# A change to a kernel

A Trainium2 kernel in raw Bass. Each change is traced through the code before it is run; then its result is given, and at the end why.

## The inputs

From the reference program:

~~~python
kernel_name = 'mk_xattn_ffn_d1_seqx_r4_a8d2b6'
~~~

The reference program's inputs, by name, type and shape:

~~~text
x: float32 [16, 256, 256]
ctx_1024: float32 [16, 77, 256]
L0_xattn_w_q: float32 [256, 256]
L0_xattn_b_q: float32 [256]
L0_xattn_w_k: float32 [256, 256]
L0_xattn_b_k: float32 [256]
L0_xattn_w_v: float32 [256, 256]
L0_xattn_b_v: float32 [256]
L0_xattn_w_o: float32 [256, 256]
L0_xattn_b_o: float32 [256]
L0_ffn_router_w: float32 [256, 8]
L0_ffn_gate_w: float32 [8, 256, 1024]
L0_ffn_up_w: float32 [8, 256, 1024]
L0_ffn_down_w: float32 [8, 1024, 256]
~~~

## The kernel

This version passes the check below. Parts that the changes do not touch are left out, as marked.

~~~python
from contextlib import ExitStack
import numpy as np
import concourse.bass as bass
from concourse import mybir
from concourse.alu_op_type import AluOpType as ALU
F32 = mybir.dt.float32
F16 = mybir.dt.float16
I32 = mybir.dt.int32
U32 = mybir.dt.uint32
ACT = mybir.ActivationFunctionType
AX = mybir.AxisListType
P = 128
B, S, D = 16, 256, 256
KS = 77
H, DK = 16, 16
E, F = 8, 1024
T = B * S
KC = D // P
NT = S // P
FC = F // P
VW = DK + 1
SIDES = 2
PAIRS = H // SIDES
QUARTERS = P // (SIDES * DK)
BLOCK = SIDES * DK
PACKED = 3 * BLOCK
FULL = PACKED + H
PAIR_UNITS = ((0, 3), (3, 6), (6, 8))
UNITS = NT * len(PAIR_UNITS)
PACKS = 3 * 16
EPS = 1e-5
WS = 32.0
S_SCALE = 1.0 / (WS * WS * 4.0)
H_DOWN = 1.0 / 256.0
TS = 256
TILE = P
LEAST = 4
PAD = LEAST * TILE
TILES = 2 * T // TILE + LEAST * E
REGION = T + PAD
RW = D + E + 1
WCOLS = 3 * KC * F
PIECE = 512
PIECES = WCOLS // PIECE
EARLY_FROM, EARLY_TO = 3, 6
PIECES_AT = (0, 2, 4, 6, 8, 10, 12)
PREPARING = 3
STEPS = 2
FS = FC // STEPS
RSQRT_SEED = 0x5F3759DF
LN_STEPS = 1 + 3 + 9 + 1
ROUTE = 3
STAGES = 6
CONSTANTS = 11
SCATTER = 2 * NT * 16
class At:
    def __init__(self, plus, reg=None, times=0):
        self.plus, self.reg, self.times = plus, reg, times
    def __add__(self, n):
        return At(self.plus + n, self.reg, self.times)
    def __sub__(self, n):
        return self + (-n)
    def value(self, per, k=0):
        n = per * self.plus + k
        return n if self.reg is None else self.reg * (per * self.times) + n
def after(eng, sem, value):
    if not isinstance(value, int) or value > 0:
        eng.wait_ge(sem, value)
def apart(eng, passed):
    eng.sem_inc(passed, 1)
def build(nc, x, ctx_t, w_q, b_q, w_k, b_k, w_v, b_v, w_o, b_o, router_w, gate_w, up_w, down_w, out):
    rows_dram = nc.dram_tensor("expert_rows", (E * REGION, RW), F32, kind="Internal").ap()
    q_dram = nc.dram_tensor("packed_queries", (P, 2, KC * S), F16, kind="Internal").ap()
    k_dram = nc.dram_tensor("packed_keys", (P, 2, KC * SIDES * KS), F16, kind="Internal").ap()
    x_tiles = x.rearrange("(b t p) d -> b p t d", t=NT, p=P)
    out_tiles = out[0:T, :].rearrange("(b t p) d -> b p t d", t=NT, p=P)
    with ExitStack() as stack:
        def sb(name, shape, dt=F32):
            return stack.enter_context(nc.sbuf_tensor(name, shape, dt))
        def bank(name):
            return stack.enter_context(nc.psum_tensor(name, [P, 512], F32))
        def sem(name):
            return stack.enter_context(nc.semaphore(name))
        ident = sb("ident", [P, P])
        ident16 = sb("ident16", [P, P], F16)
        before = sb("before", [P, P], F16)
# ... lines 87 to 113 left out
        xin = sb("xin", [P, NT, D])
        xn = sb("xn", [P, NT, D])
# ... lines 116 to 142 left out
        x2 = sb("x2", [P, 2, NT, D])
        x2n = sb("x2n", [P, NT, D])
        x2t = sb("x2t", [P, KC, 2, S], F16)
        rows = sb("rows", [P, 2, NT, RW])
# ... lines 147 to 203 left out
        x_in = sem("x_in")
        xres_in = sem("xres_in")
        cx_in = sem("cx_in")
        xn_ready = sem("xn_ready")
        xt_turned = sem("xt_turned")
# ... lines 209 to 211 left out
        q_hi_ready = sem("q_hi_ready")
        q_lo_ready = sem("q_lo_ready")
# ... lines 214 to 244 left out
        x2_ready = sem("x2_ready")
        x_summed = sem("x_summed")
        x2_summed = sem("x2_summed")
# ... lines 248 to 259 left out
        expl_ready = sem("expl_ready")
        both_ready = sem("both_ready")
        ranks_made = sem("ranks_made")
        cw_ready = sem("cw_ready")
        slots_ready = sem("slots_ready")
        row_ready = sem("row_ready")
        scattered = sem("scattered")
        x2_out = sem("x2_out")
        counted = sem("counted")
        tables_ready = sem("tables_ready")
        pad_out = sem("pad_out")
        raw_in = sem("raw_in")
        raw_free = sem("raw_free")
# ... lines 273 to 287 left out
        def load_expert(eng, e):
            for m, w in enumerate((gate_w, up_w)):
                eng.dma_start(e_stage[:, m * KC * F:(m + 1) * KC * F].rearrange("p (c f) -> p c f", c=KC),
                              w[bass.ds(e, 1), :, :].rearrange("a (c p) f -> p (a c) f", p=P)).then_inc(e_in, 16)
            eng.dma_start(e_stage[:, 2 * KC * F:].rearrange("p (c d) -> p c d", c=FC),
                          down_w[bass.ds(e, 1), :, :].rearrange("a (c p) d -> p (a c) d", p=P)).then_inc(e_in, 16)
        def batches(eng, body, in_between=None):
            for first in range(STAGES):
                body(*[At(first - stage) if first >= stage else None for stage in range(STAGES)])
            with eng.Fori(0, (B - STAGES) // 2) as k:
                for odd in range(2):
                    body(*[At(STAGES + odd - stage, k, 2) for stage in range(STAGES)])
            if in_between:
                in_between()
            for first in range(B, B + STAGES - 1):
                body(*[At(first - stage) if first - stage < B else None for stage in range(STAGES)])
        def early_pieces(n):
            per = PIECES // (EARLY_TO - EARLY_FROM)
            if n and n.reg is None and EARLY_FROM <= n.plus < EARLY_TO:
                return range((n.plus - EARLY_FROM) * per, (n.plus - EARLY_FROM + 1) * per)
            return ()
# ... lines 309 to 320 left out
        def _(sp):
# ... lines 322 to 332 left out
            load_expert(sp, 0)
            def load_x(j):
                after(sp, xn_ready, j.value(NT))
                sp.dma_start(xin[:], x_tiles[bass.ds(j.value(1), 1)].rearrange("a p t d -> p (a t) d")).then_inc(x_in, 16)
            def load_cx(j):
                after(sp, cx_lo_ready, j.value(1))
                sp.dma_start(cx[:], ctx_t[bass.ds(j.value(1), 1)].rearrange("a (c p) k -> p (a c) k", p=P)).then_inc(cx_in, 16)
            def store_k(j):
                after(sp, k_sided, j.value(SIDES, SIDES))
                apart(sp, passed)
                after(sp, k_packed, j.value(PACKS))
                sp.dma_start(k_dram, k_sides[:].rearrange("p l m a k -> p l (m a k)")).then_inc(k_stored, 16)
            def store_q(j, part, ready):
                after(sp, ready, j.value(KC, KC))
                apart(sp, passed)
                after(sp, q_packed, j.value(PACKS))
                sp.dma_start(q_dram[:, part, :], q_parts[:, part].rearrange("p m s -> p (m s)")).then_inc(q_stored[part], 16)
            def pack_max(j):
                after(sp, max_t_ready, j.value(1, 1))
                apart(sp, passed)
                after(sp, st_made, j.value(PAIRS, -PAIRS))
                sp.dma_start(q_pack[PACKED:FULL, j.plus % 2, :, :],
                             max_t[:].unsqueeze(1).broadcast_to([H, PAIRS, S])).then_inc(max_packed, 16)
# ... lines 356 to 371 left out
            def store_c(j):
                after(sp, x2_ready, j.value(1, 1))
                sp.dma_start(out_tiles[bass.ds(j.value(1), 1)].rearrange("a p t d -> p (a t) d"), x2[:, j.plus % 2]).then_inc(x2_out, 16)
            def load_c(j):
                after(sp, x2_ready, j.value(1))
                sp.dma_start(xres[:], x_tiles[bass.ds(j.value(1), 1)].rearrange("a p t d -> p (a t) d")).then_inc(xres_in, 16)
            def body(i, loads=True):
                n, a, c = [i - back if i.reg is not None or 0 <= i.plus - back < B else None for back in (0, 1, 3)]
                if n:
                    store_k(n)
                    if loads:
                        load_cx(n + 1)
                        load_x(n + 1)
                if c:
                    store_c(c)
                    if c.reg is not None or c.plus + 1 < B:
                        load_c(c + 1)
                if n:
                    store_q(n, 0, q_hi_ready)
                    store_q(n, 1, q_lo_ready)
                if a:
                    pack_max(a)
                if n:
                    pack_k(n)
                    pack_q(n)
            for first in range(4):
                body(At(first))
            with sp.Fori(0, (B - 6) // 2) as k:
                for odd in range(2):
                    body(At(4 + odd, k, 2))
            for first in range(B - 2, B + 3):
                body(At(first), first + 1 < B)
            def pad_expert(e):
                at = sp.value_load(pad_i[0:1, e:e + 1], min_val=0, max_val=E * REGION - PAD)
                sp.dma_start(rows_dram[bass.ds(at, PAD), :].rearrange("(s p) w -> p s w", p=P),
                             pads[:]).then_inc(pad_out, 16)
            sp.wait_ge(tables_ready, 3)
            sp.wait_ge(const_ready, CONSTANTS)
            pad_expert(0)
            sp.wait_ge(scattered, SCATTER * B)
            sp.wait_ge(pad_out, 16)
            sp.dma_start(raw[:], rows_dram[0:TILE, :]).then_inc(raw_in, 16)
            first = 0
            for e in range(E):
                n = tile_count(sp, e)
                if e + 1 < E:
# ... lines 418 to 435 left out
        def _(pe):
            def three(dst, a_hi, a_lo, b_hi, b_lo, chunks, ends=True):
                for c in range(chunks):
                    pe.matmul(dst, a_hi(c), b_hi(c), start=c == 0, stop=False)
                    pe.matmul(dst, a_hi(c), b_lo(c), start=False, stop=False)
                    mm = pe.matmul(dst, a_lo(c), b_hi(c), start=False, stop=ends and c == chunks - 1)
                return mm
            def turn_x(j):
                after(pe, xn_ready, j.value(NT, NT))
                after(pe, kv_full, j.value(KC, KC))
                for t in range(NT):
                    for c in range(KC):
                        mm = pe.transpose(ps_a[:, c * S + t * P:c * S + (t + 1) * P], xn[:, t, c * P:(c + 1) * P], ident[:])
                mm.then_inc(xt_turned, 1)
            def project_k(j):
                par = j.plus % 2
                after(pe, cx_lo_ready, j.value(1, 1))
                after(pe, v_ready, j.value(1))
                for m in range(KC):
                    mm = three(ps_a[:, m * KS:(m + 1) * KS],
                               lambda c: w_hi[:, 1, c, m * P:(m + 1) * P], lambda c: w_lo[:, 1, c, m * P:(m + 1) * P],
                               lambda c: cx_hi[:, par, c, :], lambda c: cx_lo[:, par, c, :], KC)
                mm.then_inc(kv_made, 1)
            def project_v(j):
                par = j.plus % 2
                after(pe, q_lo_ready, j.value(KC, KC))
                three(ps_a[0:KS, D:2 * D],
                      lambda c: cx_hi[:, par, c, :], lambda c: cx_lo[:, par, c, :],
                      lambda c: w_hi[:, 2, c, :], lambda c: w_lo[:, 2, c, :], KC).then_inc(v_made, 1)
            def project_q(j):
                after(pe, xt_lo_ready, j.value(1, 1))
                for m in range(KC):
                    mm = three(ps_a[:, m * S:(m + 1) * S],
                               lambda c: w_hi[:, 0, c, m * P:(m + 1) * P], lambda c: w_lo[:, 0, c, m * P:(m + 1) * P],
                               lambda c: xt_hi[:, c, :], lambda c: xt_lo[:, c, :], KC)
                mm.then_inc(q_made, 1)
            def score(j, u):
                par = j.plus % 2
                t, (first, end) = unit_pairs(u)
                if u == 0:
                    after(pe, q_packed, j.value(PACKS, PACKS))
                    after(pe, k_packed, j.value(PACKS, PACKS))
                    after(pe, max_t_ready, j.value(1))
                else:
                    after(pe, max_ready, j.value(UNITS, u))
                for pair in range(first, end):
                    at = (pair - first) * SIDES * KS
                    mm = pe.matmul(ps_score[:, at:at + SIDES * KS].rearrange("p (a k) -> p a k", a=SIDES),
                                   q_pack[0:PACKED, par, pair, t * P:(t + 1) * P], k_pack[0:PACKED, par, pair, :, :],
                                   start=True, stop=True)
                mm.then_inc(s_made, 1)
            def turn_max(j):
                after(pe, max16_ready, j.value(1, 1))
                for t in range(NT):
                    mm = pe.transpose(ps_max[:, t * P:(t + 1) * P], max16[:, t, :], ident16[:])
                mm.then_inc(max_turned, 1)
            def score_t(j, pair):
                par = j.plus % 2
                if pair == 0:
                    after(pe, max_packed, j.value(16, 16))
                after(pe, exp_ready, j.value(PAIRS, pair - 1))
                for side in range(SIDES):
                    mm = pe.matmul(ps_scores_t[pair % 2][0:KS, side * S:(side + 1) * S], k_pack[0:FULL, par, pair, side, :],
                                   q_pack[0:FULL, par, pair, :], start=True, stop=True)
                mm.then_inc(st_made, 1)
            def weigh_values(j, pair):
                par = j.plus % 2
                if pair == 0:
                    after(pe, v_ready, j.value(1, 1))
                    after(pe, att_ready, j.value(NT))
                after(pe, exp_ready, j.value(PAIRS, pair + 1))
                for side, h in enumerate(heads_of(pair)):
                    for t in range(NT):
                        mm = pe.matmul(ps_att[t][:, h * VW:(h + 1) * VW],
                                       probs_t[:, pair, side * S + t * P:side * S + (t + 1) * P],
                                       v_own[:, par, h, :], start=True, stop=True)
                mm.then_inc(pv_made, 1)
            def turn_att(j):
                after(pe, att_ready, j.value(NT, NT))
                after(pe, x2_ready, j.value(1))
                for t in range(NT):
                    for c in range(KC):
                        mm = pe.transpose(ps_c[:, c * S + t * P:c * S + (t + 1) * P], att[:, t, c * P:(c + 1) * P], ident[:])
                mm.then_inc(at_turned, 1)
            def project_o(j):
# ... lines 521 to 528 left out
                mm.then_inc(o_made, 1)
            def turn_x2(r, par):
                after(pe, row_ready, r.value(3, 3))
                after(pe, slot_taken, r.value(2))
# ... lines 533 to 538 left out
                mm.then_inc(x2_turned, 1)
            def router(r):
                after(pe, x2t_ready, r.value(1, 1))
                for t in range(NT):
                    mm = three(ps_logits[:, t, :],
                               lambda c: x2t[:, c, 0, t * P:(t + 1) * P], lambda c: x2t[:, c, 1, t * P:(t + 1) * P],
                               lambda c: r_hi[:, c, :], lambda c: r_lo[:, c, :], KC)
                mm.then_inc(logits_made, 1)
            def ranks(r):
                after(pe, both_ready, r.value(1, 1))
                pe.matmul(ps_ranks[0], before[:], both16[:, 0, :], start=True, stop=True)
                pe.matmul(ps_ranks[1], before[:], both16[:, 1, :], start=True, stop=False)
                pe.matmul(ps_ranks[1], ones16[:], both16[:, 0, :], start=False, stop=True)
                pe.matmul(ps_ranks[2], ones16[:], both16[:, 0, :], start=True, stop=False)
                pe.matmul(ps_ranks[2], ones16[:], both16[:, 1, :], start=False, stop=True).then_inc(ranks_made, 1)
            pe.wait_ge(const_ready, CONSTANTS)
            pe.wait_ge(w_lo_ready, 5)
            pe.wait_ge(bo_ready, 6)
            pe.wait_ge(v_clear, 1)
            three(ps_c[0:1, 0:D], lambda c: bv_hi[:, c:c + 1], lambda c: bv_lo[:, c:c + 1],
                  lambda c: w_hi[:, 3, c, :], lambda c: w_lo[:, 3, c, :], KC).then_inc(bv_turned, 1)
            def body(n, a, b, c, r, z):
                if c:
                    weigh_values(c, 7)
                if a:
                    project_v(a)
                if b:
                    score_t(b, 0)
                    score_t(b, 1)
                if n:
                    project_k(n)
                if c:
                    turn_att(c)
                if b:
                    weigh_values(b, 0)
                if a:
                    score(a, 0)
                if b:
                    score_t(b, 2)
                    weigh_values(b, 1)
                if a:
                    score(a, 1)
                if c:
                    project_o(c)
                if b:
                    score_t(b, 3)
                    weigh_values(b, 2)
                if a:
                    score(a, 2)
                if n:
                    turn_x(n)
                if b:
                    score_t(b, 4)
                    weigh_values(b, 3)
                if a:
                    score(a, 3)
                if b:
                    score_t(b, 5)
                if a:
                    score(a, 4)
                if b:
                    weigh_values(b, 4)
                if z:
                    ranks(z)
                if n:
                    project_q(n)
                if r:
                    turn_x2(r, r.plus % 2)
                if b:
                    score_t(b, 6)
                    weigh_values(b, 5)
                if a:
                    score(a, 5)
                if r:
                    router(r)
                if b:
                    score_t(b, 7)
                    weigh_values(b, 6)
                if a:
                    turn_max(a)
            batches(pe, body)
            def turn_rows(g):
                pe.wait_ge(raw_in, g * 16 + 16)
                parts = raw[:, 0:D].bitcast(F16)
                for c in range(KC):
                    for l in range(2):
                        mm = pe.transpose(ps_xt[:, c, l, :], parts[:, l * D + c * P:l * D + (c + 1) * P], ident16[:])
                mm.then_inc(xg_turned, 1)
            def gate_up(g, parity, s):
# ... lines 628 to 636 left out
                mm.then_inc(gu_made, 1)
            def down(g, parity, s, back=0):
                pe.wait_ge(h_lo_ready, g * STEPS + (s + 1 - back * STEPS))
                if s == 0:
                    after(pe, y_ready, g)
# ... lines 642 to 673 left out
        def _(act):
# ... lines 675 to 680 left out
            def split_x(j):
                after(act, xt_turned, j.value(1, 1))
                after(act, q_made, j.value(1))
                act.activation(xt_hi[:].rearrange("p c s -> p (c s)"), ps_a[:], ACT.Copy).then_inc(xt_hi_ready, 1)
            def split_q(j):
                after(act, q_made, j.value(1, 1))
                after(act, q_stored[0], j.value(16))
                for m in range(KC):
                    act.activation(q_parts[:, 0, m, :], ps_a[:, m * S:(m + 1) * S], ACT.Identity,
                                   bias=bq32[:, m:m + 1]).then_inc(q_hi_ready, 1)
            def full_k(j):
                after(act, kv_made, j.value(1, 1))
                after(act, k_part, j.value(2))
                for m in range(KC):
                    act.activation(k_full[:, m, :], ps_a[:, m * KS:(m + 1) * KS], ACT.Identity,
                                   bias=bk32[:, m:m + 1]).then_inc(kv_full, 1)
            def full_v(j):
                after(act, v_made, j.value(1, 1))
                after(act, pv_made, j.value(PAIRS, -PAIRS))
                act.activation(v_own[:, j.plus % 2, :, 0:DK], ps_a[0:KS, D:2 * D].rearrange("k (h w) -> k h w", w=DK),
                               ACT.Copy).then_inc(v_ready, 1)
            def exponentials(j, pair):
                after(act, st_made, j.value(PAIRS, pair + 1))
                after(act, pv_made, j.value(PAIRS, pair + 1 - PAIRS))
                act.activation(probs_t[:, pair, :], ps_scores_t[pair % 2][0:KS, :], ACT.Exp,
                               scale=S_SCALE).then_inc(exp_ready, 1)
            def copy_max(j):
                after(act, max_turned, j.value(1, 1))
                after(act, max_packed, j.value(16))
                act.activation(max_t[:], ps_max, ACT.Copy).then_inc(max_t_ready, 1)
            def split_att(j):
                after(act, at_turned, j.value(1, 1))
                after(act, o_made, j.value(1))
                act.activation(at_hi[:].rearrange("p c s -> p (c s)"), ps_c[:], ACT.Copy).then_inc(at_hi_ready, 1)
            def copy_x2(r):
                after(act, x2_turned, r.value(1, 1))
                act.activation(x2t[:].rearrange("p c l s -> p (c l s)"), ps_x2t[:].rearrange("p c l s -> p (c l s)"),
                               ACT.Copy).then_inc(x2t_ready, 1)
            def split_weights(e, parity, n):
                cols = slice(n * PIECE, (n + 1) * PIECE)
                act.activation(e_hi[:, parity, cols], e_stage[:, cols], ACT.Copy, scale=WS).then_inc(e_hi_ready, 1)
            def split_early(pieces):
                act.wait_ge(e_in, 48)
                for n in pieces:
                    split_weights(0, 0, n)
            def router_exp(r):
                after(act, shift_ready, r.value(1, 1))
                for t in range(NT):
                    act.activation(expl[:, t, :], expl[:, t, :], ACT.Exp, scale=1.0 / WS,
                                   accum_out=prob_sum[:, t:t + 1]).then_inc(expl_ready, 1)
            def norm(j, which, src, dst, used, per, ready, m):
                after(act, ln, m.value(LN_STEPS, LN_STEPS))
                after(act, used, j.value(per))
                for t in range(NT):
                    at = which * NT + t
                    act.activation(dst[:, t, :], src[:, t, :], ACT.Identity, bias=ln_bias[:, at:at + 1],
                                   scale=ln_rstd[:, at:at + 1]).then_inc(ready, 1)
            def body(n, a, b, c, r, z):
                m = n or (r and r + 4)
                if a:
                    full_v(a)
                if b:
                    exponentials(b, 0)
                if n:
                    full_k(n)
                if c:
                    split_att(c)
                if b:
                    exponentials(b, 1)
                    exponentials(b, 2)
                if n:
                    norm(n, 0, xin, xn, xt_turned, 1, xn_ready, m)
                if b:
                    exponentials(b, 3)
                if r:
                    norm(r, 1, x2[:, r.plus % 2], x2n, row_ready, 3, x2n_ready, m)
                if n:
                    split_x(n)
                if b:
                    exponentials(b, 4)
                if z:
                    router_exp(z)
                if b:
                    exponentials(b, 5)
                if n:
                    split_q(n)
                if r:
                    copy_x2(r)
                if b:
                    exponentials(b, 6)
                    exponentials(b, 7)
                if a:
                    copy_max(a)
                if early_pieces(n):
                    split_early(early_pieces(n))
            def load_next():
                act.wait_ge(e_lo_ready, PIECES)
                load_expert(act, 1)
            batches(act, body, load_next)
            def silu_step(g, s):
                act.wait_ge(gu_made, g * STEPS + (s + 1))
# ... lines 782 to 806 left out
        def _(dve):
# ... lines 808 to 817 left out
            for full, scaled in ((bq, bq32), (bk, bk32)):
                dve.tensor_scalar(scaled[:], full[:], WS, None, ALU.mult).then_inc(bias_ready, 1)
            dve.memset(ln_mv[:], 0.0).then_inc(bias_ready, 1)
            dve.wait_ge(const_ready, CONSTANTS)
# ... lines 822 to 824 left out
            dve.memset(row_ones[:], WS).then_inc(bo_ready, 1)
            dve.tensor_scalar(bo_wide[:], bo[:], WS, None, ALU.mult).then_inc(bo_ready, 1)
            dve.tensor_scalar(bv32[:], bv[:], WS, None, ALU.mult).then_inc(bo_ready, 1)
            dve.wait_ge(bo_ready, 4)
# ... lines 829 to 841 left out
            def sum_x(j, which, src, come, per, ready):
                after(dve, come, j.value(per, per))
                for t in range(NT):
                    ins = dve.bn_stats(ln_stats[:, which * NT + t, :], src[:, t, :])
                ins.then_inc(ready, 1)
            def statistics(m, n, c):
                cols = slice(0 if n else NT, 2 * NT if c else NT)
                var, tmp, rstd, bias, mv = ln_var[:, cols], ln_tmp[:, cols], ln_rstd[:, cols], ln_bias[:, cols], ln_mv[:, cols, :]
                done = 0
                def step(ins):
                    nonlocal done
                    ins.then_inc(ln, 1)
                    done += 1
                def settle():
                    after(dve, ln, m.value(LN_STEPS, done))
                if n:
                    after(dve, x_summed, n.value(1, 1))
                if c:
                    after(dve, x2_summed, c.value(1, 1))
                apart(dve, passed)
                for at in range(2 * NT)[cols]:
                    ins = dve.bn_aggr(ln_mv[:, at, :], ln_stats[:, at, :])
                step(ins)
                yield
                settle()
                step(dve.tensor_scalar(var, mv[:, :, 1], EPS, None, ALU.add))
                yield
                settle()
                step(dve.tensor_scalar(tmp.bitcast(I32), var.bitcast(I32), 1, None, ALU.logical_shift_right))
                yield
                settle()
                if n:
                    after(dve, xn_ready, n.value(NT))
                if c:
                    after(dve, x2n_ready, c.value(NT))
                step(dve.tensor_scalar(rstd.bitcast(I32), tmp.bitcast(I32), -1.0, float(RSQRT_SEED), ALU.mult, ALU.add))
                for _ in range(3):
                    yield
                    settle()
                    step(dve.tensor_tensor(tmp, rstd, rstd, ALU.mult))
                    yield
                    settle()
                    step(dve.scalar_tensor_tensor(tmp, tmp, -0.5, var, ALU.mult, ALU.mult))
                    yield
                    settle()
                    step(dve.scalar_tensor_tensor(rstd, tmp, 1.5, rstd, ALU.add, ALU.mult))
                yield
                settle()
                step(dve.scalar_tensor_tensor(bias, mv[:, :, 0], -1.0, rstd, ALU.mult, ALU.mult))
                assert done == LN_STEPS
            def low_x(j):
                after(dve, xt_hi_ready, j.value(1, 1))
                dve.tensor_tensor(xt_lo[:].rearrange("p c s -> p (c s)"), ps_a[:], xt_hi[:].rearrange("p c s -> p (c s)"),
                                  ALU.subtract).then_inc(xt_lo_ready, 1)
            def low_q(j):
                after(dve, q_hi_ready, j.value(KC, KC))
                after(dve, q_stored[1], j.value(16))
                for m in range(KC):
                    dve.scalar_tensor_tensor(q_parts[:, 1, m, :], ps_a[:, m * S:(m + 1) * S], bq32[:, m:m + 1],
                                             q_parts[:, 0, m, :], ALU.add, ALU.subtract).then_inc(q_lo_ready, 1)
            def maximum(j, u):
                t, (first, end) = unit_pairs(u)
                after(dve, s_made, j.value(UNITS, u + 1))
                dve.tensor_reduce(row_max[:, t, first * SIDES:end * SIDES],
                                  ps_score[:, 0:(end - first) * SIDES * KS].rearrange("p (h k) -> p h k", k=KS),
                                  AX.X, ALU.max).then_inc(max_ready, 1)
            def shrink_max(j):
                after(dve, max_ready, j.value(UNITS, UNITS))
                after(dve, max_turned, j.value(1))
                dve.tensor_scalar(max16[:], row_max[:], S_SCALE, None, ALU.mult).then_inc(max16_ready, 1)
            def normalize(i, t, between):
                heads = ps_att[t][:, 0:H * VW].rearrange("p (h w) -> p h w", h=H)
                after(dve, pv_made, i.value(PAIRS, PAIRS))
                dve.reciprocal(inv_sum[:, t, :], heads[:, :, DK]).then_inc(inv_ready, 1)
                between()
                after(dve, inv_ready, i.value(NT, t + 1))
                after(dve, at_turned, i.value(1))
                dve.tensor_tensor(att[:, t, :].rearrange("p (h w) -> p h w", h=H), heads[:, :, 0:DK],
                                  twos(inv_sum[:, t, :]).broadcast_to([P, H, DK]), ALU.mult).then_inc(att_ready, 1)
            def low_att(j):
                after(dve, at_hi_ready, j.value(1, 1))
                dve.tensor_tensor(at_lo[:].rearrange("p c s -> p (c s)"), ps_c[:], at_hi[:].rearrange("p c s -> p (c s)"),
                                  ALU.subtract).then_inc(at_lo_ready, 1)
            def residual(j):
# ... lines 926 to 929 left out
                dve.scalar_tensor_tensor(x2[:, j.plus % 2].rearrange("p t d -> p (t d)"), ps_c[:], 1.0 / (WS * WS),
                                         xres[:].rearrange("p t d -> p (t d)"), ALU.mult, ALU.add).then_inc(x2_ready, 1)
            def wide(ap):
                return ap.unsqueeze(2).broadcast_to([P, NT, E])
            def route_top(r):
                done = 0
                def step(ins):
                    nonlocal done
                    ins.then_inc(route, 1)
                    done += 1
                def settle():
                    after(dve, route, r.value(ROUTE, done))
                after(dve, logits_made, r.value(1, 1))
                apart(dve, passed)
                for t in range(NT):
                    ins = dve.max(top[:, t, :], ps_logits[:, t, :])
                step(ins)
                yield
                settle()
                after(dve, cw_ready, r.value(1))
                dve.tensor_tensor(expl[:], ps_logits, wide(top[:, :, 0]), ALU.subtract).then_inc(shift_ready, 1)
                apart(dve, passed)
                for t in range(NT):
                    ins = dve.max_index(top_at[:, t, :], top[:, t, :], ps_logits[:, t, :])
                step(ins)
                yield
                settle()
                after(dve, slots_ready, r.value(1))
                step(dve.tensor_tensor(pick[:], expert_f[:].unsqueeze(1).unsqueeze(2).broadcast_to([P, NT, 2, E]),
                                       top_at[:, :, 0:2].unsqueeze(3).broadcast_to([P, NT, 2, E]), ALU.is_equal))
                yield
                settle()
                dve.tensor_tensor(both16[:], pick[:, :, 0, :], pick[:, :, 1, :], ALU.add).then_inc(both_ready, 1)
            def invert_sums(r):
                after(dve, expl_ready, r.value(NT, NT))
                after(dve, cw_ready, r.value(1))
                dve.reciprocal(prob_inv[:], prob_sum[:]).then_inc(inverted, 1)
            def take_slots(r):
                after(dve, ranks_made, r.value(1, 1))
                after(dve, slots_ready, r.value(1))
                dve.tensor_tensor(slot[:], ps_rank_pair, next_row[:].unsqueeze(1).broadcast_to([P, NT, E]), ALU.add).then_inc(slot_taken, 1)
                after(dve, slot_taken, r.value(2, 1))
                dve.tensor_tensor(next_row[:], ps_ranks[NT], next_row[:], ALU.add).then_inc(slot_taken, 1)
            def low_weights(e, parity, n):
                cols = slice(n * PIECE, (n + 1) * PIECE)
                dve.wait_ge(e_hi_ready, e * PIECES + (n + 1))
                dve.scalar_tensor_tensor(e_lo[:, parity, cols], e_stage[:, cols], WS, e_hi[:, parity, cols],
                                         ALU.mult, ALU.subtract).then_inc(e_lo_ready, 1)
            def low_early(pieces):
                for n in pieces:
                    low_weights(0, 0, n)
            def body(n, a, b, c, r, z):
                m = n or (r and r + 4)
                under_way = []
                def between():
                    for chain in under_way:
                        next(chain, None)
                def run(stage, *args):
                    stage(*args)
                    between()
                def start(chain):
                    under_way.append(chain)
                def complete():
                    while under_way:
                        under_way[:] = [chain for chain in under_way if next(chain, False) is None]
                if c and c.reg is None and c.plus == 0:
                    whole_bias()
                if n:
                    sum_x(n, 0, xin[:], x_in, 16, x_summed)
                if m:
                    start(statistics(m, n, r))
                    between()
                if c:
                    run(normalize, c, 0, between)
                    run(normalize, c, 1, between)
                between()
                if a:
                    run(maximum, a, 0)
                between()
                if c:
                    run(low_att, c)
                between()
                if a:
                    run(maximum, a, 1)
                complete()
                if z:
                    start(route_top(z))
                    between()
                if a:
                    run(maximum, a, 2)
                if c:
                    run(residual, c)
                    run(sum_x, c, 1, x2[:, c.plus % 2], x2_ready, 1, x2_summed)
                complete()
                if a:
                    maximum(a, 3)
                if n:
                    low_x(n)
                if a:
                    maximum(a, 4)
                if z:
                    take_slots(z)
                    invert_sums(z)
                if a:
                    maximum(a, 5)
                    shrink_max(a)
                if n:
                    low_q(n)
                if early_pieces(n):
                    low_early(early_pieces(n))
            batches(dve, body)
            dve.wait_ge(slots_ready, B)
            done = 0
            def step(ins):
                nonlocal done
                ins.then_inc(counted, 1)
# ... lines 1046 to 1052 left out
            dve.tensor_copy(pad_i[:], next_row[0:1, :]).then_inc(tables_ready, 1)
            dve.tensor_scalar(rest_i[:], tiles_f[:, E - 1:E], -1.0, None, ALU.add).then_inc(tables_ready, 1)
            def take_rows(g):
                dve.wait_ge(xg_turned, g + 1)
# ... lines 1057 to 1112 left out
        def _(pool):
# ... lines 1114 to 1140 left out
            pool.dma_start(out[T:T + TS, :].rearrange("(s p) d -> p s d", p=P), pads[:, 0:TS // P, 0:D]).then_inc(added, 16)
            def split_cx(j):
                par = j.plus % 2
                after(pool, cx_in, j.value(16, 16))
                after(pool, v_made, j.value(1, -1))
                apart(pool, passed)
                pool.tensor_copy(cx_hi[:, par], cx[:]).then_inc(cx_hi_ready, 1)
                after(pool, cx_hi_ready, j.value(1, 1))
                pool.tensor_tensor(cx_lo[:, par], cx[:], cx_hi[:, par], ALU.subtract).then_inc(cx_lo_ready, 1)
            def split_k(j):
                after(pool, kv_full, j.value(KC, KC))
# ... lines 1152 to 1157 left out
                after(pool, k_stored, j.value(16))
                apart(pool, passed)
                for side in range(SIDES):
                    pool.tensor_scalar(k_sides[:, :, :, side, :], k_parts[:],
                                       own_side[:, side:side + 1], None, ALU.mult).then_inc(k_sided, 1)
            def make_rows(j, par):
                after(pool, scattered, j.value(SCATTER, -SCATTER))
                parts = rows[:, par, :, 0:D].bitcast(F16)
                apart(pool, passed)
                pool.tensor_copy(rows[:, par, :, RW - 1].bitcast(I32), token_i[:]).then_inc(row_ready, 1)
                after(pool, x2n_ready, j.value(NT, NT))
                apart(pool, passed)
                pool.tensor_copy(parts[:, :, 0:D], x2n[:]).then_inc(row_ready, 1)
                after(pool, row_ready, j.value(3, 2))
                pool.tensor_tensor(parts[:, :, D:2 * D], x2n[:], parts[:, :, 0:D], ALU.subtract).then_inc(row_ready, 1)
                pool.tensor_scalar(token_i[:], token_i[:], float(S), None, ALU.add).then_inc(token_ready, 1)
                after(pool, token_ready, j.value(1, 1))
            def combine_weights(r, par):
                after(pool, expl_ready, r.value(NT, NT))
                after(pool, both_ready, r.value(1, 1))
                after(pool, cw_ready, r.value(1))
                apart(pool, passed)
                pool.tensor_tensor(weight[:], both16[:], expl[:], ALU.mult).then_inc(weighed, 1)
                after(pool, weighed, r.value(1, 1))
                after(pool, inverted, r.value(1, 1))
                pool.tensor_tensor(rows[:, par, :, D:D + E], weight[:], prob_inv[:].unsqueeze(2).broadcast_to([P, NT, E]),
                                   ALU.mult).then_inc(cw_ready, 1)
            def place(r, par):
                after(pool, slot_taken, r.value(2, 1))
                pool.tensor_tensor(slot_of[:], pick[:], slot[:].unsqueeze(2).broadcast_to([P, NT, 2, E]), ALU.mult).then_inc(slot_step, 1)
                after(pool, slot_step, r.value(4, 1))
                pool.tensor_tensor(slot_4[:], slot_of[:, :, :, 0:4], slot_of[:, :, :, 4:8], ALU.add).then_inc(slot_step, 1)
                after(pool, slot_step, r.value(4, 2))
                pool.tensor_tensor(slot_2[:], slot_4[:, :, :, 0:2], slot_4[:, :, :, 2:4], ALU.add).then_inc(slot_step, 1)
                after(pool, slot_step, r.value(4, 3))
                pool.tensor_tensor(slot_f[:], slot_2[:, :, :, 0], slot_2[:, :, :, 1], ALU.add).then_inc(slot_step, 1)
                after(pool, slot_step, r.value(4, 4))
                apart(pool, passed)
                pool.tensor_copy(slot_u[:, par, :, :], slot_f[:]).then_inc(slots_ready, 1)
            def scatter(r, par):
                after(pool, cw_ready, r.value(1, 1))
                after(pool, slots_ready, r.value(1, 1))
                apart(pool, passed)
                for t in range(NT):
                    for k in range(2):
                        pool.indirect_dma_start(rows_dram, bass.IndirectOffsetOnAxis(slot_u[:, par, t, k:k + 1], 0),
                                                rows[:, par, t, :], None).then_inc(scattered, 16)
            def body(n, a, b, c, r, z):
                if n:
                    split_cx(n)
                    split_k(n)
                if r:
                    make_rows(r, r.plus % 2)
                if z:
                    combine_weights(z, z.plus % 2)
                    place(z, z.plus % 2)
                    scatter(z, z.plus % 2)
            pool.wait_ge(side_ready, 1)
            pool.wait_ge(r_in, 96)
            batches(pool, body)
            pool.wait_ge(x2_out, 16 * B)
            pool.wait_ge(tables_ready, 3)
            total = 0
            for e in range(E):
                total = pool.snap(total + tile_count(pool, e))
            with pool.Fori(0, total) as g:
# ... lines 1224 to 1226 left out
                pool.indirect_dma_start(out, bass.IndirectOffsetOnAxis(tok_row[:], 0),
                                        y_sb[:], None, compute_op=ALU.add).then_inc(added, 16)
def kernel(**inputs):
    import concourse.bacc as bacc
# ... lines 1231 to 1246 left out
    args = [nc.dram_tensor(n, a.shape, mybir.dt.from_np(a.dtype), kind="ExternalInput").ap() for n, a in arrays.items()]
    args.append(nc.dram_tensor("out_0", (T + TS, D), F32, kind="ExternalOutput").ap())
# ... lines 1249 to 1252 left out
~~~

## The check

Each version is built for the chip and then run in the instruction-level simulator with its race detector on. The run must end, and the outputs must be finite and agree with the reference within bounds. A version can fail by a data race, a semaphore race, a deadlock, NaN or inf, wrong values, a read of memory that it has not written, or a refusal by the build. The simulator fills memory that was never written with NaN and refuses most reads of bytes that still belong to an earlier tile.

## Change 1, to the kernel above

~~~diff
--- before.py
+++ after.py
@@ -263,7 +263,7 @@
         cw_ready = sem("cw_ready")
         slots_ready = sem("slots_ready")
         row_ready = sem("row_ready")
-        scattered = sem("scattered")
+        scattered = [sem("scattered_even"), sem("scattered_odd")]
         x2_out = sem("x2_out")
         counted = sem("counted")
         tables_ready = sem("tables_ready")
@@ -375,32 +375,24 @@
             def load_c(j):
                 after(sp, x2_ready, j.value(1))
                 sp.dma_start(xres[:], x_tiles[bass.ds(j.value(1), 1)].rearrange("a p t d -> p (a t) d")).then_inc(xres_in, 16)
-            def body(i, loads=True):
-                n, a, c = [i - back if i.reg is not None or 0 <= i.plus - back < B else None for back in (0, 1, 3)]
+            def body(p, n, a, b, c, r):
+                if p and (p.reg is not None or p.plus):
+                    load_x(p)
+                    load_cx(p)
                 if n:
                     store_k(n)
-                    if loads:
-                        load_cx(n + 1)
-                        load_x(n + 1)
+                    store_q(n, 0, q_hi_ready)
+                    store_q(n, 1, q_lo_ready)
                 if c:
                     store_c(c)
                     if c.reg is not None or c.plus + 1 < B:
                         load_c(c + 1)
-                if n:
-                    store_q(n, 0, q_hi_ready)
-                    store_q(n, 1, q_lo_ready)
                 if a:
                     pack_max(a)
                 if n:
                     pack_k(n)
                     pack_q(n)
-            for first in range(4):
-                body(At(first))
-            with sp.Fori(0, (B - 6) // 2) as k:
-                for odd in range(2):
-                    body(At(4 + odd, k, 2))
-            for first in range(B - 2, B + 3):
-                body(At(first), first + 1 < B)
+            batches(sp, body)
             def pad_expert(e):
                 at = sp.value_load(pad_i[0:1, e:e + 1], min_val=0, max_val=E * REGION - PAD)
                 sp.dma_start(rows_dram[bass.ds(at, PAD), :].rearrange("(s p) w -> p s w", p=P),
@@ -408,7 +400,8 @@
             sp.wait_ge(tables_ready, 3)
             sp.wait_ge(const_ready, CONSTANTS)
             pad_expert(0)
-            sp.wait_ge(scattered, SCATTER * B)
+            for par in range(2):
+                sp.wait_ge(scattered[par], SCATTER * B // 2)
             sp.wait_ge(pad_out, 16)
             sp.dma_start(raw[:], rows_dram[0:TILE, :]).then_inc(raw_in, 16)
             first = 0
@@ -557,18 +550,21 @@
             pe.wait_ge(v_clear, 1)
             three(ps_c[0:1, 0:D], lambda c: bv_hi[:, c:c + 1], lambda c: bv_lo[:, c:c + 1],
                   lambda c: w_hi[:, 3, c, :], lambda c: w_lo[:, 3, c, :], KC).then_inc(bv_turned, 1)
-            def body(n, a, b, c, r, z):
+            def body(p, n, a, b, c, r):
                 if c:
                     weigh_values(c, 7)
                 if a:
                     project_v(a)
                 if b:
                     score_t(b, 0)
+                if n:
+                    project_k(n)
+                if b:
                     score_t(b, 1)
-                if n:
-                    project_k(n)
                 if c:
                     turn_att(c)
+                if n:
+                    turn_x(n)
                 if b:
                     weigh_values(b, 0)
                 if a:
@@ -578,44 +574,43 @@
                     weigh_values(b, 1)
                 if a:
                     score(a, 1)
+                if n:
+                    project_q(n)
+                if b:
+                    score_t(b, 3)
                 if c:
                     project_o(c)
-                if b:
-                    score_t(b, 3)
+                if a:
+                    score(a, 2)
+                if b:
                     weigh_values(b, 2)
-                if a:
-                    score(a, 2)
-                if n:
-                    turn_x(n)
-                if b:
                     score_t(b, 4)
-                    weigh_values(b, 3)
                 if a:
                     score(a, 3)
-                if b:
-                    score_t(b, 5)
-                if a:
-                    score(a, 4)
-                if b:
-                    weigh_values(b, 4)
-                if z:
-                    ranks(z)
-                if n:
-                    project_q(n)
                 if r:
                     turn_x2(r, r.plus % 2)
                 if b:
+                    weigh_values(b, 3)
+                if a:
+                    score(a, 4)
+                if b:
+                    score_t(b, 5)
+                if r:
+                    router(r)
+                if b:
+                    weigh_values(b, 4)
+                if a:
+                    score(a, 5)
+                if b:
                     score_t(b, 6)
                     weigh_values(b, 5)
-                if a:
-                    score(a, 5)
                 if r:
-                    router(r)
+                    ranks(r)
+                if a:
+                    turn_max(a)
                 if b:
                     score_t(b, 7)
                     weigh_values(b, 6)
-                if a:
-                    turn_max(a)
             batches(pe, body)
             def turn_rows(g):
                 pe.wait_ge(raw_in, g * 16 + 16)
@@ -735,44 +730,44 @@
                     at = which * NT + t
                     act.activation(dst[:, t, :], src[:, t, :], ACT.Identity, bias=ln_bias[:, at:at + 1],
                                    scale=ln_rstd[:, at:at + 1]).then_inc(ready, 1)
-            def body(n, a, b, c, r, z):
+            def body(p, n, a, b, c, r):
                 m = n or (r and r + 4)
+                if n:
+                    norm(n, 0, xin, xn, xt_turned, 1, xn_ready, m)
                 if a:
                     full_v(a)
                 if b:
                     exponentials(b, 0)
                 if n:
                     full_k(n)
+                if b:
+                    exponentials(b, 1)
                 if c:
                     split_att(c)
-                if b:
-                    exponentials(b, 1)
-                    exponentials(b, 2)
-                if n:
-                    norm(n, 0, xin, xn, xt_turned, 1, xn_ready, m)
-                if b:
-                    exponentials(b, 3)
+                if n:
+                    split_x(n)
                 if r:
                     norm(r, 1, x2[:, r.plus % 2], x2n, row_ready, 3, x2n_ready, m)
-                if n:
-                    split_x(n)
-                if b:
+                if b:
+                    exponentials(b, 2)
+                if n:
+                    split_q(n)
+                if b:
+                    exponentials(b, 3)
                     exponentials(b, 4)
-                if z:
-                    router_exp(z)
-                if b:
-                    exponentials(b, 5)
-                if n:
-                    split_q(n)
                 if r:
                     copy_x2(r)
                 if b:
+                    exponentials(b, 5)
                     exponentials(b, 6)
+                if r:
+                    router_exp(r)
+                if a:
+                    copy_max(a)
+                if b:
                     exponentials(b, 7)
-                if a:
-                    copy_max(a)
-                if early_pieces(n):
-                    split_early(early_pieces(n))
+                if early_pieces(p):
+                    split_early(early_pieces(p))
             def load_next():
                 act.wait_ge(e_lo_ready, PIECES)
                 load_expert(act, 1)
@@ -978,8 +973,8 @@
             def low_early(pieces):
                 for n in pieces:
                     low_weights(0, 0, n)
-            def body(n, a, b, c, r, z):
-                m = n or (r and r + 4)
+            def body(p, n, a, b, c, r):
+                m = p or (c and c + 4)
                 under_way = []
                 def between():
                     for chain in under_way:
@@ -994,49 +989,50 @@
                         under_way[:] = [chain for chain in under_way if next(chain, False) is None]
                 if c and c.reg is None and c.plus == 0:
                     whole_bias()
-                if n:
-                    sum_x(n, 0, xin[:], x_in, 16, x_summed)
+                if c:
+                    normalize(c, 0, between)
+                    normalize(c, 1, between)
+                if a:
+                    maximum(a, 0)
+                if c:
+                    low_att(c)
+                if n:
+                    low_x(n)
+                if a:
+                    maximum(a, 1)
+                if n:
+                    low_q(n)
+                if c:
+                    residual(c)
+                if a:
+                    maximum(a, 2)
+                if c:
+                    sum_x(c, 1, x2[:, c.plus % 2], x2_ready, 1, x2_summed)
+                if p:
+                    sum_x(p, 0, xin[:], x_in, 16, x_summed)
                 if m:
-                    start(statistics(m, n, r))
+                    start(statistics(m, p, c))
                     between()
-                if c:
-                    run(normalize, c, 0, between)
-                    run(normalize, c, 1, between)
+                if a:
+                    run(maximum, a, 3)
                 between()
-                if a:
-                    run(maximum, a, 0)
                 between()
-                if c:
-                    run(low_att, c)
+                if a:
+                    run(maximum, a, 4)
+                if r:
+                    start(route_top(r))
+                    between()
                 between()
-                if a:
-                    run(maximum, a, 1)
+                between()
+                if a:
+                    run(maximum, a, 5)
+                    run(shrink_max, a)
                 complete()
-                if z:
-                    start(route_top(z))
-                    between()
-                if a:
-                    run(maximum, a, 2)
-                if c:
-                    run(residual, c)
-                    run(sum_x, c, 1, x2[:, c.plus % 2], x2_ready, 1, x2_summed)
-                complete()
-                if a:
-                    maximum(a, 3)
-                if n:
-                    low_x(n)
-                if a:
-                    maximum(a, 4)
-                if z:
-                    take_slots(z)
-                    invert_sums(z)
-                if a:
-                    maximum(a, 5)
-                    shrink_max(a)
-                if n:
-                    low_q(n)
-                if early_pieces(n):
-                    low_early(early_pieces(n))
+                if r:
+                    take_slots(r)
+                    invert_sums(r)
+                if early_pieces(p):
+                    low_early(early_pieces(p))
             batches(dve, body)
             dve.wait_ge(slots_ready, B)
             done = 0
@@ -1161,7 +1157,7 @@
                     pool.tensor_scalar(k_sides[:, :, :, side, :], k_parts[:],
                                        own_side[:, side:side + 1], None, ALU.mult).then_inc(k_sided, 1)
             def make_rows(j, par):
-                after(pool, scattered, j.value(SCATTER, -SCATTER))
+                after(pool, scattered[par], j.value(SCATTER // 2, -par * SCATTER // 2))
                 parts = rows[:, par, :, 0:D].bitcast(F16)
                 apart(pool, passed)
                 pool.tensor_copy(rows[:, par, :, RW - 1].bitcast(I32), token_i[:]).then_inc(row_ready, 1)
@@ -1201,17 +1197,18 @@
                 for t in range(NT):
                     for k in range(2):
                         pool.indirect_dma_start(rows_dram, bass.IndirectOffsetOnAxis(slot_u[:, par, t, k:k + 1], 0),
-                                                rows[:, par, t, :], None).then_inc(scattered, 16)
-            def body(n, a, b, c, r, z):
-                if n:
-                    split_cx(n)
+                                                rows[:, par, t, :], None).then_inc(scattered[par], 16)
+            def body(p, n, a, b, c, r):
+                if n:
                     split_k(n)
                 if r:
                     make_rows(r, r.plus % 2)
-                if z:
-                    combine_weights(z, z.plus % 2)
-                    place(z, z.plus % 2)
-                    scatter(z, z.plus % 2)
+                if p:
+                    split_cx(p)
+                if r:
+                    combine_weights(r, r.plus % 2)
+                    place(r, r.plus % 2)
+                    scatter(r, r.plus % 2)
             pool.wait_ge(side_ready, 1)
             pool.wait_ge(r_in, 96)
             batches(pool, body)
~~~

### Trace

1. Hunks in order.
- `scattered` becomes two semaphores, even and odd.
- SP: the body takes `p, n, a, b, c, r` through `batches`; x and ctx loads move to `p`, stores are reordered; the final wait covers both semaphores.
- PE: new lags; `turn_x`, `project_q`, `turn_x2`, `router`, `ranks`, `turn_max` move (`ps_a`, `ps_score`, `ps_x2t`, `ps_logits`, `ps_ranks`, `ps_max`).
- ACT: `norm(n)` goes first; `router_exp` takes `r`; `copy_max` precedes `exponentials(b, 7)`.
- DVE: sums and statistics go to `p` and `c`; `route_top`, `take_slots`, `invert_sums` take `r`.
- Pool: `make_rows` waits per parity; `split_cx` takes `p`; placing takes `r`.

2. Lags. `batches` gives lags 0 to 5: p=0, n=1, a=2, b=3, c=4, r=5. The prologue covers i=0..5, the loop runs (16-6)/2 = 5 trips for i=6..15, the tail i=16..20. At i=20 only r=15 is left. In the loop r is `At(1+odd, k, 2)`, so `r.plus % 2` is the real parity.

3. Scatter counts. SCATTER is 64. `j.value(SCATTER // 2, -par * SCATTER // 2)` gives 0 for j=0 and 1, 64 for j=2 (batch 0), 64 for j=3 (batch 1), and 32*14-0 = 448 for j=14 (seven even batches). The first loop trip, j=1, gives reg*64+0. SP waits for 64*16//2 = 512 = 8*64 on each. Can another batch's increments meet a parity wait? Batch j-1 may now be in flight at `make_rows(j)`, but it raises the other semaphore, and batch j has not been issued, so each wait is for every outstanding increment. The Trainium skill warns about two DMAs in flight sharing a semaphore; here only the full total is used. `slot_u[:, par]` and `rows[:, par]` are both rewritten after that wait.

4. Do the scatters see complete rows? `scatter(r)` waits for `cw_ready` and `slots_ready`. `place` waits for `slot_taken`, which follows `ranks(r)`; on PE that follows `router(r)` and `turn_x2(r)`, which waits for `after(pe, row_ready, r.value(3, 3))`. All three row writes are therefore complete, across Q7 cores too.

5. Statistics indices. DVE has `m = p or (c and c+4)`, ACT `m = n or (r and r+4)`. Batch n's statistics were made one iteration earlier, where p=n and c=n-4=r. `norm` waits for 14*(m+1), the end of that chain. At i=17, r=12 and ACT's m is 16; DVE made m=16 at i=16 with c=12. At i=20, m=19 was made at i=19 with c=15. May DVE overwrite `ln_rstd` early? The chain waits for `xn_ready >= 2p`, which is `norm(p-1)`, and `x2n_ready >= 2c`, which is `norm(c-1)`. Both run on ACT in the same iteration. `ln_mv` and the temporaries belong to DVE; `complete()` issues the rest of each chain before the next iteration, and the next chain starts behind its waits on `x_summed` or `x2_summed`, which DVE's later `bn_stats` raise.

6. Loads. `load_x(p)` waits for `xn_ready >= 2p`, so `xin` is free after `norm(p-1)`, and `sum_x(p-1)` precedes that through `ln`. `load_cx(p)` waits for `cx_lo_ready >= p`. The skip at p=0 matches the former code, which loaded only n+1 in the body, so batch 0 comes from the left-out SP preamble. `split_cx(p)` waits for `v_made >= p-1`, hence batch p-2, whose `project_k` came earlier on PE; the `cx_hi` and `cx_lo` parity halves are free.

7. `ps_a`. `project_v(a)` waits for `q_lo_ready` of a, issued last iteration. `project_k(n)` waits for `v_ready >= n`, that is `full_v(n-1)`. `turn_x(n)` waits for `kv_full`; `project_q(n)` waits for `xt_lo_ready`, after both reads of the transposed x. Each new writer of the bank is behind the last reader.

8. `turn_x2` waits for `slot_taken >= 2r`, which suggests that logits and ranks share its bank; the allocation is left out. Sharing still works: `copy_x2` precedes `router` through `x2t_ready`, `route_top` reads logits before `both_ready`, which gates `ranks`, and `take_slots` gates the next `turn_x2`. `ps_max` is guarded by `score(a, 0)`'s wait for `max_t_ready >= a`; `turn_max` waits for `max16_ready`, after all six maxima. Its exact bank is left out, but that wait is the guard expected of sharing with `ps_score`.

9. Deadlock, first part, middle iteration. PE runs `weigh_values(c, 7)`, `project_v(a)` and `score_t(b, 0)` on results of the previous iteration. ACT does `norm(n)`, `full_v(a)` (needs `pv_made >= 8a-8`, batch c, just done), `exponentials(b, 0)` and `full_k(n)`. PE then has `project_k`, `score_t(b, 1)`, `turn_att` (DVE's `normalize(c)` comes first on DVE) and `turn_x`. ACT follows with `exponentials(b, 1)`, `split_att`, `split_x`, `norm(r)`. DVE does `maximum(a, 0)`, `low_att`, `low_x`, `maximum(a, 1)`; PE issues `score(a, 0)`, `score(a, 1)`, then `project_q`. No circle: `score(a, 1)` needs only `maximum(a, 0)`.

10. Second part. `score(a, 2)` needs `maximum(a, 1)`. ACT's `split_q` needs `project_q`, already issued, and DVE's `low_q` follows it. `weigh_values(b, 2)` needs `exponentials(b, 2)`, which is before `split_q`. `score(a, 3)` waits for `maximum(a, 2)`, after `residual(c)`; `project_o(c)` is earlier on PE. The extra waits inside `residual` and `project_o` are left out. `turn_x2(r)` needs `make_rows(r)`; Pool has only `split_k(n)` in front, which needs `kv_full`. `router` needs `copy_x2`, behind `exponentials(b, 4)`, whose `score_t(b, 4)` is earlier.

11. Third part: can `route_top` block a maximum that PE needs? It is started after `maximum(a, 4)` and waits for `logits_made`; PE issues `router(r)` after `score(a, 4)` and before `score(a, 5)`, so DVE proceeds. `maximum(a, 5)` needs `score(a, 5)`, issued before `ranks`. `complete()` then gives `both_ready`, PE does `ranks` and `turn_max`, and `shrink_max` was already issued. ACT's `copy_max` precedes `exponentials(b, 7)`, while PE has `turn_max` before `score_t(b, 7)`: the orders agree. `score_t(b, 7)` asks for `exp_ready >= 8b+6`, the first six exponentials, ahead of `router_exp` on ACT.

12. SP. Loads need `norm(n)`, `store_k` needs Pool, `store_q` needs `low_q`, `store_c` needs `residual`, `pack_max` needs `copy_max`. DVE's `sum_x(p)` uses the load at the top of the SP body, and behind `pack_max` stand only `pack_k(n)` and `pack_q(n)`, whose batch `score` takes one iteration later, so nothing behind `pack_max` is needed in the same iteration. The bodies of `pack_k` and `pack_q` are left out; n, a and b keep their relative lags of one and two.

13. Single buffers of the routing chain. `route_top(r)` rewrites `expl` after `cw_ready >= r` and `pick` and `both16` after `slots_ready >= r`, all from the former iteration. `prob_sum` is rewritten after `shift_ready`, which DVE gives after `invert_sums(r-1)`. `x2[c % 2]` last held batch c-2; the previous chain waited for `x2n_ready >= 2(c-1)`, so that norm has finished.

14. Tail and early work. `early_pieces(p)` fires at p=3, 4, 5 on ACT and DVE, four pieces each, 12 in all, so `load_next` is satisfied. `load_c(c+1)` stops at c=15.

15. Weighing. No fault is found. The riskiest access is `make_rows` writing `rows[:, par]` while the other parity's scatter is in flight; `after(pool, scattered[par], j.value(SCATTER // 2, -par * SCATTER // 2))` closes it. What remains is left-out waits and bank placement. The forecast is a pass.

Verdict before the run: it passes the check (chance of passing: 86 in 100).

### Result

The version passed the check. It also gave the right result on a Trainium2 chip.

## Why change 1 passed

A near version failed with a semaphore race:

~~~text
SemaphoreRace: Pool (I-9051) waits for semaphore $172 scattered >= 64, which can be met by Pool (I-8911) (incremented it to 16), Pool (I-8914) (incremented it to 32), Pool (I-8917) (incremented it to 48), Pool (I-8920) (incremented it to 64) and also by Pool (I-9021) (incremented it to 80), Pool (I-9024) (incremented it to 96), Pool (I-9027) (incremented it to 112), Pool (I-9030) (incremented it to 128): on hardware the wait may pass after either.
~~~

From that version to this one:

~~~diff
--- before.py
+++ after.py
@@ -264,5 +264,5 @@
         slots_ready = sem("slots_ready")
         row_ready = sem("row_ready")
-        scattered = sem("scattered")
+        scattered = [sem("scattered_even"), sem("scattered_odd")]
         x2_out = sem("x2_out")
         counted = sem("counted")
@@ -401,5 +401,6 @@
             sp.wait_ge(const_ready, CONSTANTS)
             pad_expert(0)
-            sp.wait_ge(scattered, SCATTER * B)
+            for par in range(2):
+                sp.wait_ge(scattered[par], SCATTER * B // 2)
             sp.wait_ge(pad_out, 16)
             sp.dma_start(raw[:], rows_dram[0:TILE, :]).then_inc(raw_in, 16)
@@ -1157,5 +1158,5 @@
                                        own_side[:, side:side + 1], None, ALU.mult).then_inc(k_sided, 1)
             def make_rows(j, par):
-                after(pool, scattered, j.value(SCATTER, -SCATTER))
+                after(pool, scattered[par], j.value(SCATTER // 2, -par * SCATTER // 2))
                 parts = rows[:, par, :, 0:D].bitcast(F16)
                 apart(pool, passed)
@@ -1197,5 +1198,5 @@
                     for k in range(2):
                         pool.indirect_dma_start(rows_dram, bass.IndirectOffsetOnAxis(slot_u[:, par, t, k:k + 1], 0),
-                                                rows[:, par, t, :], None).then_inc(scattered, 16)
+                                                rows[:, par, t, :], None).then_inc(scattered[par], 16)
             def body(p, n, a, b, c, r):
                 if n:
~~~

The weakest place is `make_rows`, which rewrites `rows[:, par]` as soon as its wait on earlier scatters passes. The change puts `make_rows(r, r.plus % 2)` and `scatter(r, r.plus % 2)` in one Pool body, so batch j-1's four DMAs are already issued when `make_rows` of batch j waits. In the first kernel `make_rows(r, ...)` preceded `scatter(z, ...)` with z = r-1. Only batches up to j-2 had then been issued, and the wait for 64·j-64 covered every increment issued.

The near version kept that wait, `j.value(SCATTER, -SCATTER)`, on one semaphore. At j = 2 it asks for 64. The message lists batch 0's increments to 16 through 64, and also batch 1's to 80 through 128, so batch 1's completions could stand in for batch 0's.

Here `.then_inc(scattered[par], 16)` and `after(pool, scattered[par], j.value(SCATTER // 2, -par * SCATTER // 2))` split the count. At j = 2 the even semaphore must reach 64, and only batch 0 has been issued on it. SP waits for 512 on each.

The deciding rule is in the message: a wait must not be satisfiable by different increments. The Trainium skill supports it for DMAs: two in flight sharing a semaphore can fill each other's count.

The trace in hindsight. The forecast was right. Step 3 decided it: it saw that batch j-1 may be in flight and counted only one parity's increments, with 0, 64, 64, 448 and 512 all correct on recount.

Step 11 is false at "complete() then gives both_ready". In a middle iteration the fourth advance of `route_top`, inside `run(maximum, a, 5)`, issues it, ahead of `shrink_max`. The order stays free of a circle, since `score(a, 5)` precedes `ranks`.

Step 6 leaned on the left-out SP preamble, step 8 on a guessed bank placement, and steps 10 and 12 on left-out waits. The run settles these doubts for the checker, and the chip gave the right result.

To carry over. When a reordering puts a second batch of DMAs in flight before a wait on the first, check that the wait asks for every increment yet issued on its semaphore, or that each one it leaves out is ordered after those it counts; if neither holds, one semaphore per in-flight buffer restores the first.
